# A change to a kernel

A Trainium2 kernel in raw Bass. Each change is traced through the code before it is run; then its result is given, and at the end why.

## The inputs

From the reference program:

~~~python
kernel_name = 'mk_decoder_postln_d2_seqx_r8_b56c59'
~~~

The reference program's inputs, by name, type and shape:

~~~text
x: float32 [16, 64, 128]
ctx_1024: float32 [16, 64, 128]
mask_Bx1x1xS2_ik0: int32 [16, 1, 1, 64]
L0_attn_wq: float32 [128, 128]
L0_attn_bq: float32 [128]
L0_attn_wk: float32 [128, 128]
L0_attn_bk: float32 [128]
L0_attn_wv: float32 [128, 128]
L0_attn_bv: float32 [128]
L0_attn_wp: float32 [128, 128]
L0_attn_bp: float32 [128]
L0_xattn_Wq: float32 [128, 128]
L0_xattn_bq: float32 [128]
L0_xattn_Wk: float32 [128, 128]
L0_xattn_bk: float32 [128]
L0_xattn_Wv: float32 [128, 128]
L0_xattn_bv: float32 [128]
L0_xattn_Wo: float32 [128, 128]
L0_xattn_bo: float32 [128]
L0_ffn_gate_w: float32 [8, 128]
L0_ffn_wg: float32 [8, 512, 128]
L0_ffn_wu: float32 [8, 512, 128]
L0_ffn_wd: float32 [8, 128, 512]
L1_attn_W_qkv: float32 [128, 3072]
L1_attn_W_out: float32 [1024, 128]
L1_xattn_Wq: float32 [128, 128]
L1_xattn_Wk: float32 [128, 128]
L1_xattn_Wv: float32 [128, 128]
L1_xattn_Wo: float32 [128, 128]
L1_ffn_W_fc: float32 [512, 128]
L1_ffn_ln_w: float32 [512]
L1_ffn_ln_b: float32 [512]
L1_ffn_W_proj: float32 [128, 512]
~~~

## The kernel

This version passes the check below. Parts that the changes do not touch are left out, as marked.

~~~python
from contextlib import ExitStack
import numpy as np
import concourse.bass as bass
from concourse import mybir
F32 = mybir.dt.float32
BF16 = mybir.dt.bfloat16
F32R = mybir.dt.float32r
I32 = mybir.dt.int32
U32 = mybir.dt.uint32
ALU = mybir.AluOpType
ACT = mybir.ActivationFunctionType
AX = mybir.AxisListType
P = 128
BATCH, SEQ = 16, 64
NT = BATCH * SEQ // P
# ... lines 16 to 19 left out
EXPERTS, INNER = 8, 512
CH = INNER // P
BANK = 512
# ... lines 23 to 53 left out
def decoder_kernel(nc, A, out):
    with ExitStack() as ctx:
# ... lines 56 to 66 left out
            def at(self, n):
                return self.sem, self.base + n
# ... lines 69 to 73 left out
        PS = ctx.enter_context(nc.psum_tensor("banks", [P, 8, BANK], F32))
        B_S, B_PT, B_Y, B_OX, B_K, B_Q = 0, 2, 4, 5, 6, 7
        cst = sb("cst", [P, C_END])
        X = sb("X", [P, NT, P])
        XR = sb("XR", [P, NT, P])
        XT = sb("XT", [P, NT * P])
        CT = sb("CT", [P, NT * P])
        WT = sb("WT", [P, 12, P])
        PR = sb("PR", [P, 2, HEADS * SEQ])
# ... lines 83 to 86 left out
        FCT = sb("FCT", [P, 2, CH, P])
# ... lines 88 to 120 left out
        pk = sb("pk", [P, 4, NT])
        comb = sb("comb", [P, 2, NT, EXPERTS])
        gam = sb("gam", [P, 8])
        U = sb("U", [P, 10240])
        XS = sb("XS", [P, 2, NT * P], F32R)
        WS = sb("WS", [P, 2, 3, 2, BANK], F32R)
        HS = sb("HS", [P, 2, 2, CH, BANK], F32R)
# ... lines 128 to 136 left out
        SG = PR[:, 0, :].rearrange("p (k t) -> p k t", k=2)
        HF = PR[:, 1, :].rearrange("p (k t) -> p k t", k=2)
        YE = PT[:, 1].rearrange("p r q -> p (r q)")[:, 0:BANK]
# ... lines 140 to 143 left out
        FH = region(0, 1024, "p (n i) -> p n i", n=2)
# ... lines 145 to 169 left out
        class Transposes:
# ... lines 171 to 173 left out
            def pe(self, pe, some=None):
                for g in some or range(len(self.groups)):
# ... lines 176 to 178 left out
                    last = g - len(self.banks)
                    if last >= 0:
                        pe.wait_ge(self.copied[last % 2], last // 2 + 1)
# ... lines 182 to 185 left out
            def copies(self, eng, part, some=None):
                for g in some or range(len(self.groups)):
# ... lines 188 to 190 left out
                    eng.wait_ge(self.mm, g + 1)
                    src = PS[:, self.banks[g % len(self.banks)], 0:sum(k for _, k in blocks)]
                    if part == 0:
                        eng.activation(dst, src, ACT.Copy).then_inc(self.copied[0], 1)
                    else:
                        eng.tensor_copy(dst, src).then_inc(self.copied[1], 1)
            def done(self, eng, n=None):
                n = len(self.groups) if n is None else n
                eng.wait_ge(self.copied[0], (n + 1) // 2)
                if n > 1:
                    eng.wait_ge(self.copied[1], n // 2)
        def x_group(g):
            return ([(s_cst, 16), (s_x, 16)], [(X[:, 4 * g + j, :], P) for j in range(4)], XT[:, BANK * g:BANK * (g + 1)])
# ... lines 204 to 206 left out
        def c_group(g):
            return ([(s_ctx, 16)], [(CTXR[:, 4 * g + j, :], P) for j in range(4)], CT[:, BANK * g:BANK * (g + 1)])
# ... lines 209 to 211 left out
        fct = Transposes("ternary", [([(s_tern, 1 + n)], [(FCW[:, n, c, :], P) for c in range(CH)],
                                      FCT[:, n, :, :].rearrange("p c f -> p (c f)")) for n in range(2)], [6, 7])
        class Norm:
            def __init__(self, name):
# ... lines 216 to 222 left out
                self.xev = Mark("xT_copied", NT)
# ... lines 224 to 233 left out
            def apply(self, dve, i, src):
                dve.wait_ge(*self.rstd.at(i + 1))
                dve.tensor_scalar(X[:, i, :], src, mv[:, i % 2, 0:1], rstd[:, i % 2, :],
                                  ALU.subtract, ALU.mult).then_inc(self.ln.sem, 1)
                dve.wait_ge(*self.ln.at(i + 1))
        class Stage:
            def none(self, eng, job):
# ... lines 241 to 246 left out
            def qkw_copies(self, eng, part, job):
                pass
            vw_copies = qkw_copies
            def x_pe(self, pe, job):
# ... lines 251 to 256 left out
                if i >= 1:
                    pe.wait_ge(*self.norm.xev.at(i))
                pe.transpose(PS[:, B_OX, 2 * P:3 * P], X[:, i, :], ident).then_inc(self.norm.xmm.sem, 1)
            def x_act(self, act, job):
                i = job.i
                act.wait_ge(*self.norm.xmm.at(i + 1))
                act.activation(XT[:, i * P:(i + 1) * P], PS[:, B_OX, 2 * P:3 * P], ACT.Copy).then_inc(self.norm.xev.sem, 1)
# ... lines 264 to 277 left out
            def max_dve(self, dve, job):
                i, n = job.i, job.n
                dve.wait_ge(*self.s_mm.at(i + 1))
                s = PS[:, B_S:B_S + 2, :].rearrange("q g (h k) -> q (g h) k", k=SEQ)
                dve.tensor_reduce(mx[:, n % 2, :], s, AX.X, ALU.max).then_inc(self.max.sem, 1)
                dve.wait_ge(*self.max.at(i + 1))
                if job.ago(2):
                    dve.wait_ge(*job.ago(2).p_used())
                if self.wide:
                    o = PR[:, n % 2, :].rearrange("q (u a k) -> q a u k", a=2, k=SEQ)
                    dve.tensor_tensor(o, s.rearrange("q (a u) k -> q a u k", a=2),
                                      bc(mx[:, n % 2, :].rearrange("q (a u) -> q a u", a=2), 3, SEQ),
                                      ALU.subtract).then_inc(self.sub.sem, 1)
                else:
                    dve.tensor_tensor(PR[:, n % 2, :].rearrange("q (h k) -> q h k", k=SEQ), s,
                                      bc(mx[:, n % 2, :], 2, SEQ), ALU.subtract).then_inc(self.sub.sem, 1)
            def exp_act(self, act, job):
                act.wait_ge(*self.sub.at(job.i + 1))
                p = PR[:, job.n % 2, :]
                act.activation(p, p, ACT.Exp, scale=self.scale).then_inc(self.exp.sem, 1)
            def t_pe(self, pe, job):
                i, n = job.i, job.n
                pe.wait_ge(*(self.pn if self.wide else self.exp).at(i + 1))
                for m in range(2):
                    if job.before:
                        pe.wait_ge(*job.before.pt_read(m))
# ... lines 304 to 306 left out
            def pt_act(self, act, job):
                i, n = job.i, job.n
                if job.ago(2):
                    act.wait_ge(*job.ago(2).pt_used())
                for m in range(2):
                    act.wait_ge(*self.t_mm.at(2 * i + m + 1))
                    act.activation(PT[:, n % 2, 4 * m:4 * m + 4, :].rearrange("p r q -> p (r q)"),
                                   PS[:, B_PT + m, :], ACT.Copy).then_inc(self.pt.sem, 1)
            def p_used(self, i):
                return self.t_mm.at(2 * i + 2)
            def pt_read(self, i, m):
                return self.pt.at(2 * i + m + 1)
            def s_read(self, i):
                return self.sub.at(i + 1)
        class Narrow(Stage):
# ... lines 322 to 341 left out
            def qk_pe(self, pe, job):
                i = job.i
                if self.input is not None:
                    pe.wait_ge(*self.input.xev.at(i + 1))
                if job.before:
                    for s in job.before.stage.qk_read(job.before.i):
                        pe.wait_ge(*s)
                if job.ago(3) and job.ago(3).stage.wide:
                    for s in job.ago(3).v_read():
                        pe.wait_ge(*s)
                for bank, w, src, s in ((B_K, 1, self.src, self.k_mm), (B_Q, 0, XT, self.q_mm)):
# ... lines 353 to 358 left out
            def v_pe(self, pe, job):
                i = job.i
                if job.ago(3):
                    pe.wait_ge(*job.ago(3).y_read())
                if job.before and not job.before.stage.wide:
                    for s in job.before.v_read():
# ... lines 365 to 372 left out
            def s_pe(self, pe, job):
                i, n = job.i, job.n
                pe.wait_ge(*self.q_ready.at(i + 1))
                if job.before:
                    pe.wait_ge(*job.before.s_read())
                for g in range(2):
                    pe.wait_ge(*self.kb.at(2 * i + g + 1))
                    o = PS[:, B_S + g, :]
# ... lines 381 to 387 left out
            def va_pe(self, pe, job):
# ... lines 389 to 394 left out
                if job.before:
                    pe.wait_ge(*job.before.y_read())
# ... lines 397 to 402 left out
            def y_pe(self, pe, job):
                i, n = job.i, job.n
                pe.wait_ge(*self.yn.at(i + 1))
                if job.ago(2):
                    pe.wait_ge(*job.ago(2).x_read())
                if job.before:
                    pe.wait_ge(*job.before.r_read())
# ... lines 410 to 414 left out
            def qk_act(self, act, job):
# ... lines 416 to 430 left out
                if job.ago(3):
                    act.wait_ge(*job.ago(3).stage.s_mm.at(job.ago(3).i + 1))
                act.wait_ge(s_z, 2)
                for b in range(2):
                    rows = slice(64 * b, 64 * b + 64)
                    if ab is None:
                        m = act.activation(QS[rows, n % 3, :, 64 * b:64 * b + 64],
                                           PS[rows, B_Q, 0:P].rearrange("p (g q) -> p g q", g=2), ACT.Copy)
# ... lines 439 to 443 left out
            def v_act(self, act, job):
# ... lines 445 to 447 left out
                if job.ago(3):
                    act.wait_ge(*job.ago(3).pt_used())
                for a in range(2):
                    rows = slice(64 * a, 64 * a + 64)
                    m = act.activation(VB[rows, n % 3, :, :, a, 0:DH].rearrange("p r b d -> p b r d"),
                                       PS[rows, B_Y, 384:512].rearrange("p (b r d) -> p b r d", b=2, d=DH), ACT.Copy)
                m.then_inc(self.v_ready.sem, 1)
            def y_act(self, act, job):
# ... lines 456 to 459 left out
                if self.bias is None:
                    m = act.activation(yT[:, n % 2, :], PS[:, B_OX, 0:P], ACT.Copy)
# ... lines 462 to 464 left out
            def qk_dve(self, dve, job):
                i, n, ab = job.i, job.n, self.bias
                if self.rope:
# ... lines 468 to 472 left out
                    dve.tensor_tensor(TS[:, n % 2], TS[:, n % 2], bc(cst[:, C_SIN:C_SIN + SEQ], 1, 4), ALU.mult)\
# ... lines 474 to 482 left out
                    for b in range(2):
                        rows = slice(64 * b, 64 * b + 64)
# ... lines 485 to 492 left out
                if job.ago(2):
                    dve.wait_ge(*job.ago(2).kt_used())
                if ab is None:
                    m = dve.tensor_tensor(KT[:, n % 2], PS[:, B_K, 0:P].rearrange("p (g k) -> p g k", g=2),
                                          bc(mk[:, i, :], 1, 2), ALU.mult)
                else:
                    for g in range(2):
                        m = dve.scalar_tensor_tensor(KT[:, n % 2, g], PS[:, B_K, 64 * g:64 * g + 64],
                                                     qkb[:, ab, 1, g:g + 1], mk[:, i, :], ALU.add, ALU.mult)
# ... lines 502 to 504 left out
            def y_dve(self, dve, job):
# ... lines 506 to 508 left out
                for b in range(2):
                    rows = slice(64 * b, 64 * b + 64)
# ... lines 511 to 515 left out
                for b in range(2):
                    rows = slice(64 * b, 64 * b + 64)
                    m = dve.tensor_tensor(ysb[rows, n % 2, :].rearrange("q (r a d) -> q r a d", a=2, d=DH), y[rows, b, :, :, 0:DH],
                                          bc(rs[rows, n % 2, :].rearrange("q (r a) -> q r a", a=2), 3, DH), ALU.mult)
                m.then_inc(self.yn.sem, 1)
            def blocks_pool(self, pool, job):
                i, n = job.i, job.n
                pool.wait_ge(*self.k_ready.at(i + 1))
                if job.ago(2):
                    pool.wait_ge(*job.ago(2).kb_used())
                for g in range(2):
                    pool.tensor_tensor(KB[:, n % 2, g], bc(KT[:, n % 2, g, :], 1, 8),
                                       bc(cst[:, C_HEAD:C_HEAD + 8], 2, SEQ), ALU.mult).then_inc(self.kb.sem, 1)
            def kb_used(self, i):
                return self.s_mm.at(i + 1)
            def cos_pool(self, pool, job):
                if self.rope:
# ... lines 533 to 536 left out
                    pool.tensor_tensor(TC[:, n % 2], TMP[:, n % 2], bc(cst[:, C_COS:C_COS + SEQ], 1, 4), ALU.mult)\
# ... lines 538 to 546 left out
        class Wide(Stage):
# ... lines 548 to 578 left out
            def qkw_pe(self, pe, job):
                i = job.i
                pe.wait_ge(*self.input.xev.at(i + 1))
# ... lines 582 to 584 left out
                for f in range(4):
                    bank = self.fill(pe, self.qk_fill(i) + f)
                    for k in range(4):
                        u = 4 * (f % 2) + k
                        m = pe.matmul(PS[:, bank, P * k:P * (k + 1)], w[:, f // 2, P * u:P * (u + 1)],
                                      XT[:, P * i:P * (i + 1)], start=True, stop=True)
                    m.then_inc(self.f_mm.sem, 1)
            def v_pe(self, pe, job):
                i = job.i
                w = WQKV[:, :].rearrange("f (u a d c) -> f c a u d", c=3, a=2, d=DW)
                for b in range(2):
# ... lines 596 to 599 left out
                    for a in range(2):
                        m = pe.matmul(PS[64 * a:64 * a + 64, bank, :], XT[:, SEQ * (2 * i + b):SEQ * (2 * i + b + 1)],
                                      w[:, 2, a], start=True, stop=True)
                    m.then_inc(self.f_mm.sem, 1)
            def s_pe(self, pe, job):
# ... lines 605 to 607 left out
                if job.before:
                    pe.wait_ge(*job.before.s_read())
                for a in range(2):
                    rows = slice(64 * a, 64 * a + 64)
                    for b in range(2):
                        for u in range(PAIRS):
                            m = pe.matmul(PS[64 * b:64 * b + 64, B_S + a, SEQ * u:SEQ * (u + 1)],
# ... lines 615 to 617 left out
            def weigh(self, pe, job, m):
# ... lines 619 to 624 left out
                else:
# ... lines 626 to 628 left out
                    if job.before:
                        pe.wait_ge(*job.before.y_read())
# ... lines 631 to 640 left out
            def o_pe(self, pe, job):
                i, n = job.i, job.n
                pe.wait_ge(*self.yt.at(2 * i + 2))
                if job.before:
                    pe.wait_ge(*job.before.r_read())
                if job.ago(2):
                    pe.wait_ge(*job.ago(2).x_read())
# ... lines 648 to 651 left out
            def copy(self, eng, part, o, s):
                return eng.activation(o, s, ACT.Copy) if part == 0 else eng.tensor_copy(o, s)
            def qkw_copies(self, eng, part, job):
                i, n = job.i, job.n
                if i >= 2:
                    eng.wait_ge(*self.s_mm.at(i - 1))
                for c in range(2):
                    f = self.qk_fill(i) + 2 * c + part
                    eng.wait_ge(*self.f_mm.at(f + 1))
                    self.copy(eng, part, QK[:, n % 2, c, 4 * part:4 * part + 4, :].rearrange("p u t -> p (u t)"),
                              PS[:, B_K + part, :]).then_inc((self.f_act, self.f_dve)[part].sem, 1)
            def vw_copies(self, eng, part, job):
                i, n = job.i, job.n
                if i >= 3:
                    eng.wait_ge(*self.pv.at(2 * (i - 2)))
                eng.wait_ge(s_wz, 1)
                eng.wait_ge(*self.f_mm.at(self.v_fill(i) + part + 1))
                for a in range(2):
                    rows = slice(64 * a, 64 * a + 64)
                    m = self.copy(eng, part, VW[rows, n % 3, part, :, a, :],
                                  PS[rows, B_K + part, :].rearrange("p (u d) -> p u d", d=DW))
                m.then_inc((self.f_act, self.f_dve)[part].sem, 1)
            def ya_act(self, act, job, m=0):
# ... lines 675 to 678 left out
                act.activation(YW[n % 2][:, 4 * m:4 * m + 4, :].rearrange("p u q -> p (u q)"),
                               PS[:, B_Y, :], ACT.Copy).then_inc(self.yt.sem, 1)
# ... lines 681 to 691 left out
            def norm_pool(self, pool, job):
# ... lines 693 to 695 left out
                pool.tensor_tensor(s, s, bc(rs[:, n % 2, :], 2, SEQ), ALU.mult).then_inc(self.pn.sem, 1)
        class Ternary(Stage):
            def __init__(self, name):
# ... lines 699 to 701 left out
                self.h_mm, self.gelu, self.st, self.mv = (
# ... lines 703 to 706 left out
            def s_read(self, i):
                return self.gelu.at(i + 1)
            def magnitudes(self, dve):
                dve.wait_ge(s_fc, 64)
                for n in range(2):
                    dve.tensor_reduce(gam[:, n:n + 1], FCW[:, n].rearrange("p c f -> p (c f)"), AX.X, ALU.add,
                                      apply_absolute_value=True).then_inc(self.abs.sem, 1)
            def totals(self, pe, bank_read):
                pe.wait_ge(*bank_read)
                pe.wait_ge(*self.abs.at(2))
                pe.matmul(PS[:, 6, 0:2], cst[:, C_ONES:C_ONES + P], gam[:, 0:2], start=True, stop=True)\
                    .then_inc(self.gsum.sem, 1)
            def quantize(self, dve):
                dve.wait_ge(*self.gsum.at(1))
                for s in (0.5, -0.5):
                    k = 2 if s > 0 else 4
                    dve.tensor_scalar(gam[:, k:k + 2], PS[:, 6, 0:2], s / (P * INNER), s * 1e-6, ALU.mult, ALU.add)\
                       .then_inc(self.thr.sem, 1)
                dve.wait_ge(*self.thr.at(2))
                for n in range(2):
                    w = FCW[:, n].rearrange("p c f -> p (c f)")
                    dve.tensor_scalar(FA[:, n, :], w, gam[:, 4 + n:5 + n], None, ALU.is_lt).then_inc(self.low.sem, 1)
                dve.wait_ge(*self.low.at(2))
                for n in range(2):
                    w = FCW[:, n].rearrange("p c f -> p (c f)")
                    dve.scalar_tensor_tensor(w, w, gam[:, 2 + n:3 + n], FA[:, n, :], ALU.is_gt, ALU.subtract)\
                       .then_inc(s_tern, 1)
# ... lines 734 to 742 stand in the diff
            def pt_act(self, act, job):
                pass
            def max_dve(self, dve, job):
                pass
            def exp_act(self, act, job):
                i = job.i
# ... lines 749 to 755 stand in the diff
                dve.bn_stats(hst[:, i % 2, 0:6], FH[:, i % 2, :]).then_inc(self.st.sem, 1)
                dve.wait_ge(*self.st.at(i + 1))
                dve.bn_aggr(hst[:, i % 2, 8:10], hst[:, i % 2, 0:6]).then_inc(self.mv.sem, 1)
            def hidden_pool(self, pool, job):
                i = job.i
# ... lines 761 to 764 left out
            def hidden_dve(self, dve, job):
# ... lines 766 to 769 left out
                dve.tensor_scalar(FN[:, i % 2, :], FH[:, i % 2, :], hst[:, i % 2, 8:9], hst[:, i % 2, 13:14],
                                  ALU.subtract, ALU.mult).then_inc(self.n.sem, 1)
                dve.wait_ge(*self.n.at(i + 1))
            def va_pe(self, pe, job):
# ... lines 774 to 777 left out
                elif job.before:
                    pe.wait_ge(*job.before.pt_read(0))
# ... lines 780 to 791 left out
            def o_pe(self, pe, job):
                i = job.i
                pe.wait_ge(*self.ht.at(i + 1))
                if job.before:
                    pe.wait_ge(*job.before.r_read())
                if job.ago(2) and job.ago(2).stage is not self:
                    pe.wait_ge(*job.ago(2).x_read())
                for c in range(CH):
                    m = pe.matmul(PS[:, B_OX, P:2 * P], FT[:, i % 2, c, :], FCT[:, 1, c, :], start=(c == 0), stop=(c == CH - 1))
# ... lines 801 to 805 left out
        class Tile:
            def __init__(self, stage, i, n, stream):
                self.stage, self.i, self.n, self.stream = stage, i, n, stream
            def ago(self, k):
                return self.stream[self.n - k] if self.n >= k else None
            @property
            def before(self):
                return self.ago(1)
# ... lines 814 to 827 left out
            def pt_read(self, m):
                return self.stage.pt_read(self.i, m)
            def s_read(self):
                return self.stage.s_read(self.i)
# ... lines 832 to 839 left out
            def x_read(self):
                return self.stage.norm.xev.at(self.i + 1)
# ... lines 842 to 850 left out
        def at(tiles, j):
            return tiles[j] if 0 <= j < len(tiles) else None
        def stream_pe(pe, tiles, extra):
            for j in range(len(tiles) + DEPTH):
# ... lines 855 to 860 left out
                b = at(tiles, j - 1)
                if b:
                    b.stage.qkw_pe(pe, b)
                b = at(tiles, j)
                if b:
# ... lines 866 to 872 stand in the diff
                v = at(tiles, j - 4)
                if v and (v.stage.wide or (y and y.stage.wide)):
                    v.stage.va_pe(pe, v)
                if y:
                    y.stage.o_pe(pe, y)
                if v and not (v.stage.wide or (y and y.stage.wide)):
                    v.stage.va_pe(pe, v)
                if v:
                    v.stage.vb_pe(pe, v)
# ... lines 882 to 887 stand in the diff
                if y:
                    y.stage.y_act(act, y)
                b, q, v = at(tiles, j), at(tiles, j - 1), at(tiles, j - 2)
                if q:
                    q.stage.qkw_copies(act, 0, q)
                if b:
                    b.stage.qk_act(act, b)
# ... lines 895 to 901 stand in the diff
                w = at(tiles, j - 4)
                if w:
                    w.stage.ya_act(act, w)
                if v:
                    v.stage.exp_act(act, v)
                if w:
                    w.stage.yb_act(act, w)
# ... lines 909 to 914 stand in the diff
                if y:
                    y.stage.y_dve(dve, y)
                x = at(tiles, j - 6)
                if x:
                    x.stage.ln_dve(dve, x)
# ... lines 920 to 927 left out
                b, q = at(tiles, j), at(tiles, j - 1)
                if q:
                    q.stage.qkw_copies(dve, 1, q)
                early = v and v.stage.wide
                if b and early:
# ... lines 933 to 943 stand in the diff
                if b:
                    b.stage.blocks_pool(pool, b)
                b = at(tiles, j)
                if b:
                    b.stage.cos_pool(pool, b)
                t = at(tiles, j - 3)
                if t:
                    t.stage.norm_pool(pool, t)
                    t.stage.hidden_pool(pool, t)
                y = at(tiles, j - 5)
                if y:
                    y.stage.rsqrt_pool(pool, y)
# ... lines 956 to 964 stand in the diff
                self.gate_mm, self.gate_read = Mark("logits_made"), Mark("logits_copied")
                self.top, self.topi = Mark("logits_sorted"), Mark("experts_ranked")
                self.diff, self.e2, self.den = Mark("logit_difference_made"), Mark("second_exponential_made"), Mark("pair_sum_made")
                self.p1, self.p2, self.oh, self.comb = (
                    Mark("first_weight_made"), Mark("second_weight_made"), Mark("choices_made"), Mark("expert_weights_made"))
                self.g_mm, self.u_mm, self.silu, self.mul = (
                    Mark("gates_projected"), Mark("ups_projected"), Mark("silu_made"), Mark("hidden_made"))
                self.d_mm, self.acc = Mark("downs_projected"), Mark("expert_added")
                self.w_mm, self.w_hi, self.w_lo = (
                    Mark("expert_weights_transposed"), Mark("weights_high_made"), Mark("weights_low_made"))
                self.x_hi, self.x_lo = Mark("x_high_made"), Mark("x_low_made")
                self.h_hi, self.h_lo = Mark("hidden_high_made"), Mark("hidden_low_made")
                self.y_cp, self.y_mm = Mark("expert_output_copied"), Mark("expert_output_transposed")
                self.norm = Norm("experts")
            PARTS = ((0, 0), (0, 1), (1, 0))
# ... lines 980 to 986 stand in the diff
                    pe.wait_ge(s_raw[e % 4], 48 * (e // 4 + 1))
                if g >= 2:
                    pe.wait_ge(*self.w_lo.at(g - 1))
                for c in range(CH):
                    m = pe.transpose(PS[:, 6 + g % 2, P * c:P * (c + 1)], RAW[:, e % 4, g % 3, P * c:P * (c + 1)], ident)
                m.then_inc(self.w_mm.sem, 1)
            def weights_act(self, act, g):
                act.wait_ge(*self.w_mm.at(g + 1))
                self.weights_free(act, g)
                act.activation(WS[:, g // 3 % 2, g % 3, 0, :], PS[:, 6 + g % 2, :], ACT.Copy).then_inc(self.w_hi.sem, 1)
            def weights_dve(self, dve, g):
                dve.wait_ge(*self.w_hi.at(g + 1))
# ... lines 999 to 1016 stand in the diff
                    pe.wait_ge(*self.mul.at(n - 1))
                for bank, w, s in ((n % 2, 0, self.g_mm), (2 + n % 2, 1, self.u_mm)):
                    for q, (a, b) in enumerate(self.PARTS):
                        m = pe.matmul(PS[:, bank, :], WS[:, e % 2, w, a, P * c:P * (c + 1)], XS[:, b, BANK * h:BANK * (h + 1)],
                                      start=(q == 0), stop=(q == 2))
                    m.then_inc(s.sem, 1)
# ... lines 1023 to 1032 stand in the diff
                pe.wait_ge(*self.y_cp.at(k + 1))
                for t in range(4):
                    m = pe.transpose(PS[:, 4 + k % 2, P * t:P * (t + 1)], YE[:, P * t:P * (t + 1)], ident)
                m.then_inc(self.y_mm.sem, 1)
            def turn_act(self, act, k):
                act.wait_ge(*self.d_mm.at(4 * k + 4))
# ... lines 1039 to 1062 stand in the diff
                    pe.wait_ge(*self.norm.ln.at(i + 1))
                    if i >= 2:
                        pe.wait_ge(*self.norm.xev.at(i - 1))
                    pe.transpose(PS[:, i % 2, 0:P], X[:, i, :], ident).then_inc(self.norm.xmm.sem, 1)
                pe.wait_ge(*self.norm.xev.at(NT))
            def hidden_high(self, act, n):
                k, c = n // 4, n % 4
                act.wait_ge(*self.mul.at(n + 1))
                if k >= 2:
                    act.wait_ge(*self.d_mm.at(n - 7))
                act.activation(HS[:, k % 2, 0, c, :], HF[:, n % 2, :], ACT.Copy).then_inc(self.h_hi.sem, 1)
            def hidden_low(self, dve, n):
                k, c = n // 4, n % 4
                dve.wait_ge(*self.h_hi.at(n + 1))
# ... lines 1077 to 1106 stand in the diff
                for t in range(NT):
# ... lines 1108 to 1117 stand in the diff
                dve.tensor_copy(topf[:, :, :], topi[:, :, 0:2]).then_inc(self.topi.sem, 1)
                dve.wait_ge(*self.e2.at(1))
                dve.tensor_scalar(pk[:, 2, :], pk[:, 1, :], 1.0, None, ALU.add).then_inc(self.den.sem, 1)
                dve.wait_ge(*self.den.at(1))
                dve.reciprocal(pk[:, 2, :], pk[:, 2, :]).then_inc(self.p1.sem, 1)
                dve.wait_ge(*self.p1.at(1))
                dve.tensor_tensor(pk[:, 3, :], pk[:, 1, :], pk[:, 2, :], ALU.mult).then_inc(self.p2.sem, 1)
                dve.wait_ge(*self.p2.at(1))
                dve.wait_ge(*self.topi.at(NT + 1))
                for r in range(2):
                    dve.tensor_tensor(comb[:, r], bc(cst[:, C_IOTA:C_IOTA + 8], 1, NT), bc(topf[:, :, r], 2, 8),
                                      ALU.is_equal).then_inc(self.oh.sem, 1)
                dve.wait_ge(*self.oh.at(2))
                for r in range(2):
                    dve.tensor_tensor(comb[:, r], comb[:, r], bc(pk[:, 2 + r, :], 2, 8), ALU.mult).then_inc(self.oh.sem, 1)
                dve.wait_ge(*self.oh.at(4))
                dve.tensor_tensor(comb[:, 0], comb[:, 0], comb[:, 1], ALU.add).then_inc(self.comb.sem, 1)
# ... lines 1135 to 1141 stand in the diff
                    t = 4 * h + j
# ... lines 1143 to 1168 stand in the diff
                norm = self.norm
                dve.wait_ge(*self.acc.at(4 * K))
                for i in range(NT + 1):
                    if i < NT:
                        norm.stats(dve, i, XR[:, i, :])
                    if i >= 1:
                        norm.apply(dve, i - 1, XR[:, i - 1, :])
            def pool(self, pool):
                pool.wait_ge(*self.w_mm.at(3 * EXPERTS))
# ... lines 1178 to 1180 left out
        a0 = Narrow("self0", 0, XT, rope=True, bias=0, row=0, next_row=1)
# ... lines 1182 to 1184 left out
        moe = Experts(a1.norm)
        wide = Wide("wide")
        wide.input = moe.norm
        a2 = Narrow("cross1", 8, CT, fill=1)
        a2.input = wide.norm
        fc = Ternary("ternary")
        fc.input = a2.norm
# ... lines 1192 to 1210 stand in the diff
            dve.wait_ge(s_mk0, 1)
# ... lines 1212 to 1224 stand in the diff
                for r in range(2):
                    eng.dma_start(qkb[64 * r:64 * r + 64, b, n, :], A[w + x].rearrange("(g p) -> p g", g=2),
                                  allow_slow_non_contiguous=True).then_inc(s_b[b], 16)
            eng.dma_start(bvc[:, b:b + 1], A[w + "v"].rearrange("(p o) -> p o", o=1)).then_inc(s_b[b], 16)
            eng.dma_start(rowb[:, b, :], A[w + o].partition_broadcast(P)).then_inc(s_b[b], 16)
        @block.sync
        def _(sp):
# ... lines 1232 to 1259 left out
            for e in range(4, EXPERTS):
                sp.wait_ge(*moe.w_mm.at(3 * (e - 3)))
                load_expert(e)
            out_v = out.rearrange("(t b) s f -> (b s) t f", b=2)
            for i in range(NT):
                sp.wait_ge(*fc.norm.ln.at(i + 1))
# ... lines 1266 to 1268 left out
        def _(pool):
# ... lines 1270 to 1281 left out
            stream_pool(pool, pre)
            moe.pool(pool)
            stream_pool(pool, post)
        @block.scalar
        def _(act):
# ... lines 1287 to 1290 left out
            stream_act(act, pre, pre_act)
            moe.act(act)
            act.wait_ge(s_fc, 64)
            stream_act(act, post, nothing)
        @block.vector
        def _(dve):
# ... lines 1297 to 1303 left out
            stream_dve(dve, pre, pre_dve)
            moe.dve(dve)
            stream_dve(dve, post, nothing)
        @block.tensor
        def _(pe):
# ... lines 1309 to 1311 left out
            stream_pe(pe, pre, pre_pe)
            moe.pe(pe)
            stream_pe(pe, post, nothing)
# ... lines 1315 to 1327 left out
~~~

## The check

Each version is built for the chip and then run in the instruction-level simulator with its race detector on. The run must end, and the outputs must be finite and agree with the reference within bounds. A version can fail by a data race, a semaphore race, a deadlock, NaN or inf, wrong values, a read of memory that it has not written, or a refusal by the build. The simulator fills memory that was never written with NaN and refuses most reads of bytes that still belong to an earlier tile.

## Change 1, to the kernel above

~~~diff
--- before.py
+++ after.py
@@ -734,9 +734,11 @@
             def s_pe(self, pe, job):
                 i = job.i
                 pe.wait_ge(*self.input.xev.at(i + 1))
-                if job.before:
-                    pe.wait_ge(*job.before.s_read())
-                pe.matmul(PS[:, B_S, :], XT[:, P * i:P * (i + 1)], FCT[:, 0].rearrange("p c f -> p (c f)"),
+                if i < 2:
+                    pe.wait_ge(*job.ago(i + 1).s_read())
+                else:
+                    pe.wait_ge(*self.gelu.at(i - 1))
+                pe.matmul(PS[:, B_S + i % 2, :], XT[:, P * i:P * (i + 1)], FCT[:, 0].rearrange("p c f -> p (c f)"),
                           start=True, stop=True).then_inc(self.h_mm.sem, 1)
             def t_pe(self, pe, job):
                 pass
@@ -749,7 +751,7 @@
                 act.wait_ge(*self.h_mm.at(i + 1))
                 if i >= 2:
                     act.wait_ge(*self.n.at(i - 1))
-                act.activation(FH[:, i % 2, :], PS[:, B_S, :], ACT.Gelu).then_inc(self.gelu.sem, 1)
+                act.activation(FH[:, i % 2, :], PS[:, B_S + i % 2, :], ACT.Gelu).then_inc(self.gelu.sem, 1)
             def sum_dve(self, dve, job):
                 i = job.i
                 dve.wait_ge(*self.gelu.at(i + 1))
@@ -866,7 +868,7 @@
                     b.stage.qk_pe(pe, b)
                 if a:
                     a.stage.v_pe(pe, a)
-                extra(pe, j)
+                extra(pe, j, False)
                 t = at(tiles, j - 3)
                 if t:
                     t.stage.t_pe(pe, t)
@@ -882,6 +884,7 @@
                 x = at(tiles, j - 6)
                 if x:
                     x.stage.x_pe(pe, x)
+                extra(pe, j, True)
         def stream_act(act, tiles, extra):
             for j in range(len(tiles) + DEPTH):
                 y = at(tiles, j - 5)
@@ -895,7 +898,7 @@
                 if v:
                     v.stage.vw_copies(act, 0, v)
                     v.stage.v_act(act, v)
-                extra(act, j)
+                extra(act, j, False)
                 t = at(tiles, j - 3)
                 if t:
                     t.stage.pt_act(act, t)
@@ -909,6 +912,7 @@
                 x = at(tiles, j - 6)
                 if x:
                     x.stage.x_act(act, x)
+                extra(act, j, True)
         def stream_dve(dve, tiles, extra):
             for j in range(len(tiles) + DEPTH):
                 y = at(tiles, j - 5)
@@ -933,11 +937,12 @@
                     b.stage.qk_dve(dve, b)
                 if v:
                     v.stage.vw_copies(dve, 1, v)
-                extra(dve, j)
+                extra(dve, j, False)
                 if y:
                     y.stage.r_dve(dve, y)
                 if b and not early:
                     b.stage.qk_dve(dve, b)
+                extra(dve, j, True)
         def stream_pool(pool, tiles):
             for j in range(len(tiles) + DEPTH):
                 b = at(tiles, j - 1)
@@ -956,9 +961,10 @@
                 x = at(tiles, j - 6)
                 if x:
                     x.stage.bias_pool(pool, x)
-        def nothing(eng, j):
+        def nothing(eng, j, late):
             pass
-        STEPS, LAG = 8 * EXPERTS, 3
+        ROUNDS = [(0, 0), (1, 0), (0, 1), (1, 1)] + [(e, h) for e in range(2, EXPERTS) for h in range(2)]
+        STEPS, LAG = 4 * len(ROUNDS), 7
         class Experts:
             def __init__(self, prev):
                 self.prev = prev
@@ -980,7 +986,8 @@
             def weights_free(self, eng, g):
                 e, w = g // 3, g % 3
                 if e >= 2:
-                    eng.wait_ge(*(self.g_mm, self.u_mm, self.d_mm)[w].at(8 * (e - 1)))
+                    steps = 4 * (ROUNDS.index((e - 2, 1)) + 1)
+                    eng.wait_ge(*(self.g_mm, self.u_mm, self.d_mm)[w].at(steps))
             def weights_pe(self, pe, g):
                 e = g // 3
                 if g % 3 == 0:
@@ -999,18 +1006,18 @@
                 w = WS[:, g // 3 % 2, g % 3]
                 dve.tensor_tensor(w[:, 1, :], PS[:, 6 + g % 2, :], w[:, 0, :], ALU.subtract).then_inc(self.w_lo.sem, 1)
             def later_weights(self, n):
-                k, c = n // 4, n % 4
-                if 2 <= k < 14 and k % 2 == 0 and c == 1:
-                    return [3 * (k // 2 + 1), 3 * (k // 2 + 1) + 1]
-                if 2 <= k < 14 and k % 2 == 1 and c == 2:
-                    return [3 * (k // 2 + 1) + 2]
+                for e in range(2, EXPERTS):
+                    steps = 4 * (ROUNDS.index((e - 2, 1)) + 1)
+                    if n == steps + (4 if e == 3 else 1):
+                        return [3 * e, 3 * e + 1]
+                    if n == steps + LAG:
+                        return [3 * e + 2]
                 return []
             def gate_up(self, pe, n):
                 k, c = n // 4, n % 4
-                e, h = k // 2, k % 2
-                if c == 0 and h == 0:
-                    pe.wait_ge(*self.w_lo.at(3 * e + 3))
-                if n < 8:
+                e, h = ROUNDS[k]
+                if c == 0:
+                    pe.wait_ge(*self.w_lo.at(3 * e + 2))
                     pe.wait_ge(*self.x_lo.at(h + 1))
                 if n >= 2:
                     pe.wait_ge(*self.silu.at(n - 1))
@@ -1023,10 +1030,12 @@
             def down(self, pe, m):
                 k, c = m // 4, m % 4
                 pe.wait_ge(*self.h_lo.at(m + 1))
+                if c == 0:
+                    pe.wait_ge(*self.w_lo.at(3 * ROUNDS[k][0] + 3))
                 if c == 0 and k >= 2:
                     pe.wait_ge(*self.acc.at(4 * (k - 1)))
                 for q, (a, b) in enumerate(self.PARTS):
-                    t = pe.matmul(PS[:, 4 + k % 2, :], WS[:, k // 2 % 2, 2, a, P * c:P * (c + 1)], HS[:, k % 2, b, c, :],
+                    t = pe.matmul(PS[:, 4 + k % 2, :], WS[:, ROUNDS[k][0] % 2, 2, a, P * c:P * (c + 1)], HS[:, k % 2, b, c, :],
                                   start=(c == 0 and q == 0), stop=(c == CH - 1 and q == 2))
                 t.then_inc(self.d_mm.sem, 1)
             def turn_pe(self, pe, k):
@@ -1039,24 +1048,73 @@
                 if k >= 1:
                     act.wait_ge(*self.y_mm.at(k))
                 act.activation(YE, PS[:, 4 + k % 2, :], ACT.Copy).then_inc(self.y_cp.sem, 1)
+            def step_pe(self, pe, n):
+                if n == 0:
+                    last = pre[-1]
+                    pe.wait_ge(*last.s_read())
+                    pe.wait_ge(*last.pt_read(1))
+                if n < STEPS:
+                    self.gate_up(pe, n)
+                if n >= LAG:
+                    self.down(pe, n - LAG)
+                if n % 4 == 0 and n >= 12:
+                    self.turn_pe(pe, n // 4 - 3)
+                for g in self.later_weights(n):
+                    if g == 6:
+                        pe.wait_ge(*self.gate_read.at(1))
+                    self.weights_pe(pe, g)
+                if n == 60:
+                    fc.totals(pe, self.w_lo.at(3 * EXPERTS))
+            def step_act(self, act, n):
+                if n < STEPS:
+                    act.wait_ge(*self.g_mm.at(n + 1))
+                    if n >= 2:
+                        act.wait_ge(*self.mul.at(n - 1))
+                    act.activation(SG[:, n % 2, :], PS[:, n % 2, :], ACT.Silu).then_inc(self.silu.sem, 1)
+                if 1 <= n <= STEPS:
+                    self.hidden_high(act, n - 1)
+                if n % 4 == 3 and n >= 11:
+                    self.turn_act(act, n // 4 - 2)
+                for g in self.later_weights(n):
+                    self.weights_act(act, g)
+                if n == 9:
+                    act.wait_ge(*self.diff.at(1))
+                    act.activation(pk[:, 1, :], pk[:, 0, :], ACT.Exp).then_inc(self.e2.sem, 1)
+            def step_dve(self, dve, n):
+                if n < STEPS:
+                    dve.wait_ge(*self.silu.at(n + 1))
+                    dve.wait_ge(*self.u_mm.at(n + 1))
+                    if n >= 2:
+                        dve.wait_ge(*self.h_lo.at(n - 1))
+                    dve.tensor_tensor(HF[:, n % 2, :], PS[:, 2 + n % 2, :], SG[:, n % 2, :], ALU.mult).then_inc(self.mul.sem, 1)
+                if 1 <= n <= STEPS:
+                    self.hidden_low(dve, n - 1)
+                for g in self.later_weights(n):
+                    self.weights_dve(dve, g)
+                if n % 4 == 1 and n >= 13:
+                    self.accumulate(dve, n // 4 - 3)
+                if n == 10:
+                    self.route(dve)
+                if n == 50:
+                    fc.magnitudes(dve)
+                if n == 62:
+                    fc.quantize(dve)
+            def x_high(self, act, h):
+                act.wait_ge(*self.prev.xev.at(4 * h + 4))
+                act.activation(XS[:, 0, BANK * h:BANK * (h + 1)], XT[:, BANK * h:BANK * (h + 1)], ACT.Copy)\
+                   .then_inc(self.x_hi.sem, 1)
+            def x_low(self, dve, h):
+                dve.wait_ge(*self.x_hi.at(h + 1))
+                x = slice(BANK * h, BANK * (h + 1))
+                dve.tensor_tensor(XS[:, 1, x], XT[:, x], XS[:, 0, x], ALU.subtract).then_inc(self.x_lo.sem, 1)
             def pe(self, pe):
                 pe.wait_ge(*self.prev.xev.at(NT))
+                pe.wait_ge(*self.w_lo.at(6))
                 for t in range(NT):
                     m = pe.matmul(PS[:, 6, 8 * t:8 * t + 8], XT[:, P * t:P * (t + 1)], gwT[:, :], start=True, stop=True)
                 m.then_inc(self.gate_mm.sem, 1)
-                for n in range(STEPS + LAG):
-                    if n < STEPS:
-                        self.gate_up(pe, n)
-                    if LAG <= n < STEPS + LAG:
-                        self.down(pe, n - LAG)
-                    if n % 4 == 0 and n >= 8:
-                        self.turn_pe(pe, n // 4 - 2)
-                    for g in self.later_weights(n):
-                        if g == 6:
-                            pe.wait_ge(*self.gate_read.at(1))
-                        self.weights_pe(pe, g)
-                    if n == 56:
-                        fc.totals(pe, self.w_lo.at(3 * EXPERTS))
+                for n in range(EARLY, STEPS + LAG):
+                    self.step_pe(pe, n)
                 self.turn_pe(pe, 2 * EXPERTS - 1)
                 fct.pe(pe)
                 for i in range(NT):
@@ -1077,30 +1135,15 @@
                 dve.tensor_tensor(HS[:, k % 2, 1, c, :], HF[:, n % 2, :], HS[:, k % 2, 0, c, :], ALU.subtract)\
                    .then_inc(self.h_lo.sem, 1)
             def act(self, act):
-                act.wait_ge(*self.prev.xev.at(NT))
-                for h in range(2):
-                    act.activation(XS[:, 0, BANK * h:BANK * (h + 1)], XT[:, BANK * h:BANK * (h + 1)], ACT.Copy)\
-                       .then_inc(self.x_hi.sem, 1)
-                act.wait_ge(*self.diff.at(1))
-                act.activation(pk[:, 1, :], pk[:, 0, :], ACT.Exp).then_inc(self.e2.sem, 1)
-                for n in range(STEPS + 1):
-                    if n < STEPS:
-                        act.wait_ge(*self.g_mm.at(n + 1))
-                        if n >= 2:
-                            act.wait_ge(*self.mul.at(n - 1))
-                        act.activation(SG[:, n % 2, :], PS[:, n % 2, :], ACT.Silu).then_inc(self.silu.sem, 1)
-                    if n >= 1:
-                        self.hidden_high(act, n - 1)
-                    if n % 4 == 3 and n >= 7:
-                        self.turn_act(act, n // 4 - 1)
-                    for g in self.later_weights(n):
-                        self.weights_act(act, g)
+                self.x_high(act, 1)
+                for n in range(EARLY, STEPS + LAG):
+                    self.step_act(act, n)
                 self.turn_act(act, 2 * EXPERTS - 1)
                 fct.copies(act, 0)
                 for i in range(NT):
                     act.wait_ge(*self.norm.xmm.at(i + 1))
                     act.activation(XT[:, i * P:(i + 1) * P], PS[:, i % 2, 0:P], ACT.Copy).then_inc(self.norm.xev.sem, 1)
-            def route(self, dve):
+            def largest(self, dve):
                 dve.wait_ge(*self.gate_mm.at(1))
                 dve.tensor_copy(lg[:, :, :].rearrange("p t e -> p (t e)"), PS[:, 6, 0:8 * NT]).then_inc(self.gate_read.sem, 1)
                 dve.wait_ge(*self.gate_read.at(1))
@@ -1108,10 +1151,7 @@
                     dve.max(top[:, t, :], lg[:, t, :]).then_inc(self.top.sem, 1)
                 dve.wait_ge(*self.top.at(NT))
                 dve.tensor_tensor(pk[:, 0, :], top[:, :, 1], top[:, :, 0], ALU.subtract).then_inc(self.diff.sem, 1)
-                for h in range(2):
-                    dve.wait_ge(*self.x_hi.at(h + 1))
-                    x = slice(BANK * h, BANK * (h + 1))
-                    dve.tensor_tensor(XS[:, 1, x], XT[:, x], XS[:, 0, x], ALU.subtract).then_inc(self.x_lo.sem, 1)
+            def route(self, dve):
                 for t in range(NT):
                     dve.max_index(topi[:, t, :], top[:, t, :], lg[:, t, :]).then_inc(self.topi.sem, 1)
                 dve.wait_ge(*self.topi.at(NT))
@@ -1135,7 +1175,7 @@
                 dve.wait_ge(*self.comb.at(1))
             def accumulate(self, dve, k):
                 dve.wait_ge(*self.y_mm.at(k + 1))
-                e, h = k // 2, k % 2
+                e, h = ROUNDS[k]
                 if k >= 2:
                     dve.wait_ge(*self.acc.at(4 * (k - 1)))
                 for j in range(4):
@@ -1143,26 +1183,11 @@
                     dve.scalar_tensor_tensor(XR[:, t, :], PS[:, 4 + k % 2, P * j:P * (j + 1)], comb[:, 0, t, e:e + 1],
                                              (X if e == 0 else XR)[:, t, :], ALU.mult, ALU.add).then_inc(self.acc.sem, 1)
             def dve(self, dve):
-                self.route(dve)
-                K = 2 * EXPERTS
-                for n in range(STEPS + 1):
-                    k, c = n // 4, n % 4
-                    if n < STEPS:
-                        dve.wait_ge(*self.silu.at(n + 1))
-                        dve.wait_ge(*self.u_mm.at(n + 1))
-                        if n >= 2:
-                            dve.wait_ge(*self.h_lo.at(n - 1))
-                        dve.tensor_tensor(HF[:, n % 2, :], PS[:, 2 + n % 2, :], SG[:, n % 2, :], ALU.mult).then_inc(self.mul.sem, 1)
-                    if n >= 1:
-                        self.hidden_low(dve, n - 1)
-                    for g in self.later_weights(n):
-                        self.weights_dve(dve, g)
-                    if c == 1 and k >= 2:
-                        self.accumulate(dve, k - 2)
-                    if n == 50:
-                        fc.magnitudes(dve)
-                    if n == 60:
-                        fc.quantize(dve)
+                self.largest(dve)
+                self.x_low(dve, 1)
+                for n in range(EARLY, STEPS + LAG):
+                    self.step_dve(dve, n)
+                K = len(ROUNDS)
                 self.accumulate(dve, K - 2)
                 self.accumulate(dve, K - 1)
                 fct.copies(dve, 1)
@@ -1192,19 +1217,31 @@
         pre, post = stream_of(a0, a1), stream_of(wide, a2, fc)
         NB = 6
         DRAIN = len(pre)
-        def pre_pe(pe, j):
-            if j == 1:
+        FIRST = {18: ([], [0]), 19: ([1], [2]), 20: ([3], [4]), 21: ([5], [6])}
+        EARLY = 7
+        def first_steps(j, late, prepare, step, eng):
+            if j == 18 and not late:
+                prepare(eng, 0)
+            if j in FIRST:
+                for n in FIRST[j][late]:
+                    step(eng, n)
+        def pre_pe(pe, j, late):
+            if j == 1 and not late:
                 later.pe(pe)
-            if j == DRAIN:
+            if j == DRAIN and not late:
                 for s in pre[-1].stage.qk_read(NT - 1):
                     pe.wait_ge(*s)
-            if j >= DRAIN:
-                moe.weights_pe(pe, j - DRAIN)
-        def pre_act(act, j):
-            if j == 1:
+            if not late and j - DRAIN in (0, 1):
+                for g in range(3 * (j - DRAIN), 3 * (j - DRAIN) + 3):
+                    moe.weights_pe(pe, g)
+            first_steps(j, late, lambda pe, h: None, moe.step_pe, pe)
+        def pre_act(act, j, late):
+            if j == 1 and not late:
                 later.copies(act, 0)
-            if j >= DRAIN:
-                moe.weights_act(act, j - DRAIN)
+            if not late and j - DRAIN in (0, 1):
+                for g in range(3 * (j - DRAIN), 3 * (j - DRAIN) + 3):
+                    moe.weights_act(act, g)
+            first_steps(j, late, moe.x_high, moe.step_act, act)
         def masks(dve):
             dve.wait_ge(s_m, 16 * 5)
             dve.tensor_scalar(mk[:, :, :], mki[:, :, :], 0.0, 1.0, ALU.is_equal, ALU.subtract).then_inc(s_mk0, 1)
@@ -1212,13 +1249,15 @@
             dve.tensor_scalar(mk[:, :, :], mk[:, :, :], -1.0, None, ALU.mult).then_inc(s_mk0, 1)
             dve.tensor_scalar(mrb[:, :, :], mri[:, :, :], 0.0, None, ALU.is_equal).then_inc(s_mk, 1)
             dve.wait_ge(s_mk0, 2)
-        def pre_dve(dve, j):
-            if j == 1:
+        def pre_dve(dve, j, late):
+            if j == 1 and not late:
                 later.copies(dve, 1)
-            if j == 2:
+            if j == 2 and not late:
                 masks(dve)
-            if j >= DRAIN:
-                moe.weights_dve(dve, j - DRAIN)
+            if not late and j - DRAIN in (0, 1):
+                for g in range(3 * (j - DRAIN), 3 * (j - DRAIN) + 3):
+                    moe.weights_dve(dve, g)
+            first_steps(j, late, moe.x_low, moe.step_dve, dve)
         def load_biases(eng, b):
             w, o = (("L0_attn_b", "p"), ("L0_xattn_b", "o"))[b]
             for n, x in enumerate("qk"):
~~~

### Trace

1. Inventory, in diff order.
- Ternary `s_pe`/`exp_act`: banks `B_S + i % 2`, waits on `s_read` or `gelu`.
- `extra(eng, j, late)`: called twice per stream iteration.
- `ROUNDS`, `STEPS`, `LAG = 7`: new expert order.
- `weights_free`, `later_weights`, `gate_up`, `down`: WS slots, `w_lo`, `g_mm`/`u_mm`/`d_mm`.
- `step_pe`/`step_act`/`step_dve`, `x_high`/`x_low`: banks 0-7, SG, HF, HS, XS, YE, XR, `acc`.
- `pe`, `act`, `largest`, `route`, `dve`: loops over `range(EARLY, STEPS + LAG)`.
- `FIRST`, `pre_*`: steps 0..6 run inside the drain of `pre`; weight groups 0..5 run at j = 16 and 17.

2. Constants. NT = 16*64/128 = 8, so `pre` has 16 tiles and DRAIN = 16. The old code did groups 0..5 at j >= 16, one each, which fits DEPTH = 6 and j up to 21. `FIRST` covers j = 18..21: steps 0; 1, 2; 3, 4; 5, 6. ROUNDS has 4 + 12 = 16 entries, so STEPS = 64 and the moe loops run n = 7..70.

3. Ternary. i=0 waits `ago(1).s_read()` and i=1 waits `ago(2).s_read()`. Both name the last a2 tile, whose subtraction reads both score banks. i=2 waits `gelu.at(1)`, the reader of bank 0 from i=0; i=7 waits `gelu.at(6)`, the reader from i=5. The bank rotation is covered.

4. Can three weight groups at j=16 lock up? Group 2 on PE waits `w_lo.at(1)`, from DVE's extra(16). The visible DVE work ahead of it needs `s_pe`, `va_pe` and `t_pe` of earlier places. The placement of `sum_dve` is in the omitted DVE lines, so whether it waits on `exp_act` of the same j cannot be seen. Nothing printed forms a cycle.

5. Early steps and aliases. SG is PR[:, 0] and HF is PR[:, 1]. Step 0 on PE waits `last.s_read()` and `last.pt_read(1)`, freeing banks 0..3. ACT has by then waited for `t_mm` of tile 15 in `pt_act`, so PE's reads of PR are over. PE also waits `x_lo.at(1)`, a DVE mark at j=18. `x_high(0)` waits `prev.xev.at(4)`, produced at j = 11+6 = 17. Step 4 is round (1, 0), and `w_lo.at(5)` comes from j=17. Steps 0..7 all use half 0 of XS; step 8 waits `x_lo.at(2)`, made in `moe.dve`. These reads have writers.

6. Weight reuse. For e=2, ROUNDS.index((0,1)) = 2 and steps = 12: groups 6, 7 at n=13 wait `g_mm`/`u_mm` 12, done at n=11. Group 8 at n=19 waits `d_mm.at(12)`, from `down(11)` at n=18. For e=3, steps = 16: groups 9, 10 at n=20 and group 11 at n=23, after `down(15)` at n=22. For e=7, steps = 48: n=49 and n=55. Group order is preserved. `gate_up` at n=16 needs `w_lo.at(8)`; `down(16)` at n=23 needs `w_lo.at(9)`, from n=19. No overwrite or cycle here.

7. HS. `hidden_high(8)` waits `d_mm.at(1)`, posted by `down(0)` at n=7, while ACT reaches it at n=9. The distance of 7 still fits two HS slots.

8. Does the new round order break XR accumulation? Round 1 (1,0) reads XR tiles 0..3 written by round 0, and k=1 has no `acc` wait. It does wait `y_mm.at(2)`, from `turn_pe(1)` at n=16, and PE passed `acc.at(4)` in `down(8)` at n=15. Round 3 similarly follows `down(16)` at n=23, which waits `acc.at(12)`, before `turn_pe(3)` at n=24. Both are ordered through PE.

9. Tail of the turn sequence. `turn_act(n // 4 - 2)` ends at n=67 with k=14, then explicit 15. `turn_pe(n // 4 - 3)` ends at n=68 with k=14, then explicit `2 * EXPERTS - 1` = 15. Each round is turned once.

10. Tail of the accumulation. `if n % 4 == 1 and n >= 13: self.accumulate(dve, n // 4 - 3)` gives n=13→0, 17→1, 41→7, 65→13 and 69→14. Since 69 < 71, the loop already does round 14. The retained lines then run `self.accumulate(dve, K - 2)`, again 14, and `self.accumulate(dve, K - 1)`. The removed loop ended at n=64, with its last in-loop call n=61→13, so it needed both explicit calls; this one does not.

11. Ordering of the duplicate. The first `accumulate(14)` writes XR tiles 0..3 and brings `acc` to 57..60. The repeat reads and writes those tiles after waiting only `y_mm.at(15)` and `acc.at(52)`, both already passed. No wait covers 57..60. The Trainium skill's Vector engine page says that the pipeline DRAIN does not make a same-engine read after write safe, and that a semaphore is wanted. This code also waits on DVE's own marks between dependent DVE operations, for example `thr.at(2)` and `den.at(1)`. So the repeat's XR read has nothing ordering it after the write.

12. Later consequence. The total is now 17*4 = 68, and `accumulate(15)` posts 65..68. `dve.wait_ge(*self.acc.at(4 * K))` asks for 64, the end of the duplicate. That wait therefore no longer covers round 15's writes of XR tiles 4..7.

13. Values. Even in perfect order, expert 7's term for tokens of half 0 is added twice wherever expert 7 is chosen. The normalized rows would be wrong. No wait is starved, since counts only rise above their targets.

14. Remaining places. `route` at n=10 precedes `accumulate(0)` at n=13; `e2` is issued by ACT at n=9 after `diff`. `gate_read.at(1)` guards bank 6 before group 6. `totals` at n=60 waits `w_lo.at(24)`, from n=55, and `quantize` at n=62 follows it. These are consistent.

15. Weighing. The duplicated `accumulate(14)` happens on every schedule. It first shows as an unordered read and write of XR on DVE, during simulation with the race detector on. The doubled expert term would only appear in the later comparison. The forecast is a data race, with wrong values as the alternative if the detector accepts program order on DVE.

Verdict before the run: it fails with a data race (chance of passing: 3 in 100).

### Result

The version failed with a data race.

~~~text
RaceCondition: Single-core race (core 0)
READ(XR) without proper synchronization with prior op WRITE(XR) which is DVE instruction #471, but this READ is only synchronized with DVE instructions through #470.
Prior Instruction I-2947 : DVE TensorScalarPtr wait:S[expert_added]>=52 out=[dt.float32@XR_set:[[1024, 128], [1, 128]]] in=[dt.float32@banks_set+2048:[[4096, 128], [1, 128]], dt.float32@comb_set+7:[[128, 128], [1, 1]], dt.float32@XR_set:[[1024, 128], [1, 128]]] op0=AluOpType.mult reverse0=False op1=AluOpType.add reverse1=False apply_transpose=False is_tensor_scalar_addr=False is_scalar_tensor_tensor=True is_tensor_tensor_scan=False negate_second_output=False  update:S[expert_added]++1
Current Instruction I-2953 : DVE TensorScalarPtr wait:S[expert_added]>=52 out=[dt.float32@XR_set:[[1024, 128], [1, 128]]] in=[dt.float32@banks_set+2048:[[4096, 128], [1, 128]], dt.float32@comb_set+7:[[128, 128], [1, 1]], dt.float32@XR_set:[[1024, 128], [1, 128]]] op0=AluOpType.mult reverse0=False op1=AluOpType.add reverse1=False apply_transpose=False is_tensor_scalar_addr=False is_scalar_tensor_tensor=True is_tensor_tensor_scan=False negate_second_output=False  update:S[expert_added]++1
~~~

## Trying a fix

Steps 10 and 11 found it. The current instruction I-2953 repeats round 14 through `self.accumulate(dve, K - 2)`; it reads XR tile 0 after `expert_added` >= 52 only, while the prior I-2947, DVE #471, wrote that tile in the n = 69 call.

~~~diff
--- before.py
+++ after.py
@@ -1189,5 +1189,4 @@
                     self.step_dve(dve, n)
                 K = len(ROUNDS)
-                self.accumulate(dve, K - 2)
                 self.accumulate(dve, K - 1)
                 fct.copies(dve, 1)
~~~

The loop adds rounds 0 to 14 and the kept call adds round 15, so each round is added once. `acc` ends at 16 * 4 = 64, which is what `acc.at(4 * K)` awaits, so the statistics follow the last writes. The doubled term goes too. The remaining risk is a fault in the norm tail or in the ternary stage's two score banks, which the first run may not have reached; their printed waits appear sufficient. Chance of passing: 90 in 100.

The patched version passed the check.

The pass confirms that deleting the repeated round removes the report and leaves correct values and a run that ends; the patched version was not run on a chip. The patch cures the fault and gives up no part of the change. The cause's "after `expert_added` >= 52 only" is too narrow: `dve.wait_ge(*self.y_mm.at(k + 1))` also orders the repeat, through `down(60)` and `acc.at(56)`, still short of 57. No other printed drain call repeats a round.

## Why change 1 failed

The rule that decides is the one the message applies: program order on DVE alone does not order a read after a write. Before the change the loop stopped one round earlier, so both explicit calls were first runs. Each then read XR tiles last written two rounds before, behind `acc.at(4 * (k - 1))`. That wait never had to cover a round run twice.

A chip that carries out the DVE operations in order gives wrong values, by the doubled term. Staleness itself is less certain. The Trainium skill's Vector engine page says that DRAIN does not protect a same-engine read after write, but also that one intervening DVE operation removed the measured staleness, and three accumulates stand between these two.

The trace in hindsight. The forecast was right. Step 10 decided it by its count of the rounds, and step 11 gave the missing wait. Step 8's ordering through PE is supported: the first run got past rounds 1 and 3 without a report, and the patched version passed with the waits of `accumulate` unchanged. The same path explains "through #470": `down(60)` waits `acc.at(56)` before `turn_pe(14)`. The early count in step 12 and the doubled term in step 13 were not reached by the failing run; both come from the duplicate call and are absent from the patched version. Steps 3, 4 and 5 lean on left-out stream order or DVE lines.

To carry over. When a software pipeline's lag and loop bound change, list the round numbers that the loop itself runs at its last trips and compare them with each drain call kept after it, separately for every engine.
